# A change to a kernel

A Trainium2 kernel in Tile. Each change is traced through the code before it is run; then its result is given, and at the end why.

## The inputs

From the reference program:

~~~python
kernel_name = 'mk_flamingo_gated_d2_seqx_r4_36c070'
~~~

The reference program's inputs, by name, type and shape:

~~~text
x: float32 [8, 256, 512]
ctx_2048: float32 [8, 256, 512]
g_xattn: float32 [2]
g_ffn: float32 [2]
L0_ffn_w_gate_up: float32 [4096, 512]
L0_ffn_w_proj: float32 [512, 2048]
L1_xattn_q_w: float32 [512, 512]
L1_xattn_q_b: float32 [512]
L1_xattn_k_w: float32 [512, 512]
L1_xattn_k_b: float32 [512]
L1_xattn_v_w: float32 [512, 512]
L1_xattn_v_b: float32 [512]
L1_xattn_k_img_w: float32 [512, 512]
L1_xattn_k_img_b: float32 [512]
L1_xattn_v_img_w: float32 [512, 512]
L1_xattn_v_img_b: float32 [512]
L1_xattn_o_w: float32 [512, 512]
L1_xattn_o_b: float32 [512]
L1_xattn_norm_q_w: float32 [512]
L1_xattn_norm_k_w: float32 [512]
L1_xattn_norm_k_img_w: float32 [512]
L1_ffn_w_norm: float32 [512]
L1_ffn_w_gv: float32 [4096, 512]
L1_ffn_w_out: float32 [512, 2048]
~~~

## The kernel

This version passes the check below. Parts that the changes do not touch are left out, as marked.

~~~python
import math
from contextlib import ExitStack
import concourse.bass as bass
import concourse.tile as tile
from concourse import mybir
from concourse.masks import make_identity
from concourse._compat import with_exitstack
F32 = mybir.dt.float32
F16 = mybir.dt.float16
BF = mybir.dt.bfloat16
F8 = mybir.dt.float8e4
U8 = mybir.dt.uint8
AF = mybir.ActivationFunctionType
ALU = mybir.AluOpType
AX = mybir.AxisListType
PSUM = bass.MemoryType.PSUM
DRAM = bass.MemoryType.DRAM
P = 128
B, S, D = 8, 256, 512
NT = B * S // P
NH, HD = 16, 32
DC = D // P
HID = 4 * D
HC = HID // P
GROUP = 64
LN_EPS = 1e-5
MAGIC = 12582912.0
MIN_SCALE = 172 * 2.0**-34
QW = 1024
UP0 = 2.0**10
H0 = 2.0**-21
GATE0 = UP0 * D * 129 / 128
TOP = 60000.0
NEVER = -1e30
MP = 3
LAG = 3
AHEAD0 = 1
YB = 4
SR = 8
@with_exitstack
def flamingo_kernel(
    ctx: ExitStack,
    tc: tile.TileContext,
    x: bass.AP,
    cx: bass.AP,
    cxT: bass.AP,
    g_xattn: bass.AP,
    g_ffn: bass.AP,
    guT: bass.AP,
    projT: bass.AP,
    q_wT: bass.AP,
    k_wT: bass.AP,
    v_wT: bass.AP,
    o_wT: bass.AP,
    q_b: bass.AP,
    k_b: bass.AP,
    v_b: bass.AP,
    o_b: bass.AP,
    nq_w: bass.AP,
    nk_w: bass.AP,
    n_w: bass.AP,
# ... lines 62 to 64 left out
):
    nc = tc.nc
    xf = x.rearrange("b s d -> (b s) d")
    of = out.rearrange("b s d -> (b s) d")
    const = ctx.enter_context(tc.tile_pool(name="const", bufs=1))
    small = ctx.enter_context(tc.tile_pool(name="small", bufs=4))
    att = ctx.enter_context(tc.tile_pool(name="att", bufs=2))
    dram = ctx.enter_context(tc.tile_pool(name="dram", bufs=1, space=DRAM))
    ps = ctx.enter_context(tc.tile_pool(name="ps", bufs=1, space=PSUM))
    part_ps = {}
    def bank(tag, shape=(P, 512), dtype=F32, name=None):
        pool, n = part_ps[tag]
        return pool.tile(list(shape), dtype, tag=tag, name=name or tag, bufs=n)
    def banks(stack, name, **tags):
        pool = stack.enter_context(
            tc.tile_pool(name=name, bufs=1, space=PSUM, reuse_waits="tile")
        )
        part_ps.clear()
        part_ps.update({tag: (pool, n) for tag, n in tags.items()})
    def pair(shape, dtype=F32, name="s"):
        return ps.tile(list(shape), dtype, tag="s", name=name, bufs=2)
    xs = {}
    stage = {}
    def reach(i, n):
        assert stage.get(i, 0) == n - 1, (i, n)
        stage[i] = n
    def want(i, n):
        assert stage.get(i, 0) == n, (i, n)
    def load_x(i, pool):
        xs[i] = pool.tile([P, D], F32, tag=f"x{i}", name=f"x{i}", bufs=1)
        nc.sync.dma_start(out=xs[i], in_=xf[i * P : (i + 1) * P, :])
    gates = const.tile([P, 4], F32, name="gates")
    nc.scalar.dma_start(out=gates[:, 0:2], in_=g_xattn.partition_broadcast(P))
    nc.scalar.dma_start(out=gates[:, 2:4], in_=g_ffn.partition_broadcast(P))
    tg = const.tile([P, 4], F32, name="tg")
    nc.scalar.activation(tg, gates, AF.Tanh)
    hid = const.tile([P, 3], F32, name="hid")
    ident = const.tile([P, P], F32, name="ident")
    make_identity(nc, ident)
    ident_b = const.tile([P, P], BF, name="ident_b")
    make_identity(nc, ident_b)
    ones = const.tile([P, HD], F32, name="ones")
    nc.gpsimd.memset(ones, 1.0)
    row1 = const.tile([1, P], F32, name="row1")
    nc.gpsimd.memset(row1, 1.0)
    junk = const.tile([P, D], BF, name="junk")
    mhalf = const.tile([P, 4], F32, name="mhalf")
    nc.gpsimd.memset(mhalf, -0.5)
    blk = const.tile([P, P], BF, name="blk")
# ... lines 114 to 116 left out
    chosen = const.tile([P, DC], F32, name="chosen")
    nc.vector.tensor_reduce(
        chosen,
        ident.rearrange("p (r k g) -> p g r k", r=4, g=DC)[:, :, :, 0:MP],
        AX.XY,
        ALU.add,
    )
    sel = const.tile([P, DC, P], BF, name="sel")
    for g in range(DC):
        nc.vector.tensor_copy(sel[:, g, :], chosen[:, g : g + 1].broadcast_to([P, P]))
    pick = const.tile([P, DC, HD], F32, name="pick")
    nc.gpsimd.memset(pick, 0.0)
    for g in range(DC):
        nc.gpsimd.memset(pick[:, g, SR * g : SR * (g + 1)], 1.0)
    own = const.tile([P, HD], F32, name="own")
    nc.vector.tensor_reduce(own, ident.rearrange("p (r c) -> p c r", r=4), AX.X, ALU.add)
    def masks(name, sign, free):
        t = const.tile([P, 4, HD], F32, tag="mask_t", name="mask_t")
        nc.gpsimd.memset(t, NEVER)
        for base, step, mult in ((0, -HD, 1), (HD - 1, HD, -1)):
            nc.gpsimd.affine_select(
                out=t, in_=t, compare_op=ALU.is_ge, fill=0.0, base=base,
                pattern=[[step, 4], [0, HD]], channel_multiplier=mult,
            )
        nc.gpsimd.affine_select(
            out=t, in_=t, compare_op=ALU.is_ge, fill=0.0, base=-1,
            pattern=[[sign * HD, 4], [sign, HD]], channel_multiplier=-sign,
        )
        moving = const.tile([P, HD], F32, tag="mask_m", name="mask_m")
        nc.vector.tensor_reduce(moving, t.rearrange("p r c -> p c r"), AX.X, ALU.add)
        rest = const.tile([P, 1], F32, tag="mask_r", name="mask_r")
        nc.vector.tensor_scalar_mul(rest, own[:, free : free + 1], NEVER)
        out = const.tile([P, HD], BF, name=f"{name}_m")
        nc.vector.tensor_scalar_add(out, moving, rest)
        fixed = const.tile([P, 4, P], BF, name=f"{name}_f")
        nc.gpsimd.memset(fixed, 0.0)
        kept = slice(0, free) if free else slice(1, HD)
        for i in range(4):
            nc.vector.tensor_copy(fixed[:, i, HD * i + kept.start : HD * i + kept.stop], own[:, kept])
            far = slice(0, HD * i) if free else slice(HD * (i + 1), P)
            n = far.stop - far.start
            if n:
                nc.vector.tensor_copy(fixed[:, i, far], own[:, free : free + 1].broadcast_to([P, n]))
        return fixed, out
    mask_q = masks("mask_q", 1, HD - 1)
    mask_k = masks("mask_k", -1, 0)
    mz = []
    for k in range(2):
        mz.append(const.tile([P, 2, P], BF, name=f"mz{k}"))
        nc.gpsimd.memset(mz[k], 0.0)
    class Tensor:
        held = False
        last = None
        def kept(self, ins):
            if self.held:
                self.last = behind(ins, self.last)
            return ins
        def matmul(self, *args, **kwargs):
            return self.kept(nc.tensor.matmul(*args, **kwargs))
        def transpose(self, *args, **kwargs):
            return self.kept(nc.tensor.transpose(*args, **kwargs))
    pe = Tensor()
    exp = [None]
    def rsqrt(src, n, mult, add):
        t = small.tile([P, 4], F32, tag="rs_t", name="rs_t")
        nc.vector.tensor_scalar(t[:, :n], src, mult, add, ALU.mult, ALU.add)
        r = small.tile([P, 4], F32, tag="rs_r", name="rs_r")
        nc.gpsimd.tensor_tensor(r[:, :n], t[:, :n], mhalf[:, :n], ALU.pow)
        return r
    def moments(tiles):
        mv = small.tile([P, 2, 2], F32, tag="ln_mv", name="ln_mv")
        for i, t in enumerate(tiles):
            st = small.tile([P, 6], F32, tag="ln_st", name="ln_st")
            nc.vector.bn_stats(st, t)
            nc.vector.bn_aggr(mv[:, i, :], st)
        return mv
    def layernorm(tiles, pool, tag, square=1.0):
        n = len(tiles)
        mv = moments(tiles)
        nc.vector.tensor_scalar_mul(mv[:, :n, 0], mv[:, :n, 0], -1.0)
        r = rsqrt(mv[:, :n, 1], n, square, square * LN_EPS)
        ys = []
        for i, t in enumerate(tiles):
            y = pool.tile([P, D], F32, tag=tag, name=tag, bufs=YB)
            nc.gpsimd.tensor_scalar(y, t, mv[:, i, 0:1], r[:, i : i + 1], ALU.add, ALU.mult)
            ys.append(y)
        return ys
    def elementwise(engine, dst, a, b, op):
        (nc.vector if engine == "V" else nc.gpsimd).tensor_tensor(dst, a, b, op)
    def behind(ins, last):
        if last is not None:
            tc.add_manual_dep(
                ins.ins,
                last.ins.name,
                mybir.DependencyInfo(mybir.DependencyClass.NoSync, mybir.DependencyReason.DATA),
                reason="behind",
            )
        return ins
    class Row:
        last = None
        def matmul(self, *args, **kwargs):
            self.last = behind(pe.matmul(*args, **kwargs), self.last)
    def diagonal(s):
        return s.rearrange("p (b k) -> p b k", b=2)[:, :, 0:P]
    def masked(row, s, fixed, moving):
        for i in range(4):
            for r in HEADS:
                rows = slice(HD * r, HD * (r + 1))
                row.matmul(
                    diagonal(s[r // 2][:, r % 2, :])[:, :, HD * i : HD * (i + 1)],
                    lhsT=fixed[rows, i, :],
                    rhs=moving[rows].unsqueeze(1).broadcast_to([HD, 2, HD]),
                    start=(i == 0),
                    stop=False,
                    skip_group_check=True,
                )
    HEADS = (2, 3, 0, 1)
    def turned(srcs, dst):
        t = pair((P, 2, DC, P), name="turned")
        for i, src in enumerate(srcs):
            for c in range(DC):
                pe.transpose(t[:, i, c, :], src[:, c * P : (c + 1) * P], ident)
        nc.scalar.copy(dst.rearrange("p c (i t) -> p i c t", i=2), t)
    def linear(dst, srcT, i, w):
        for c in range(DC):
            pe.matmul(
                dst,
                lhsT=srcT[:, c, i * P : (i + 1) * P],
                rhs=w(c),
                start=(c == 0),
                stop=(c == DC - 1),
            )
    class Attention:
        n = 0
        def __init__(self, b):
            self.b = b
            self.done_steps = 0
            self.mz = mz[Attention.n % 2]
            Attention.n += 1
        def counted(self, first, steps):
            def run(f, n):
                assert self.done_steps == n, ("order", n)
                f()
                self.done_steps += 1
            return [lambda f=f, n=n: run(f, n) for n, f in enumerate(steps, first)]
        def new(self, tag, shape, dtype=F32, bufs=2):
            return att.tile([P, *shape], dtype, tag=tag, name=tag, bufs=bufs)
        def scores(self, g):
            if g == 0:
                self.nm = small.tile([P, 4, 2, DC], F32, tag="nm", name="nm", bufs=2)
            qT, kT = self.qT, self.kT
            s = [pair((P, 2, 512)) for _ in range(2)]
            at = (0, P if self.causal else S)
            to = (P if self.causal else S, S)
            row = Row()
            if self.causal:
                masked(row, s, *mask_q)
            for qb in range(2):
                for r in HEADS:
                    rows = slice(HD * r, HD * (r + 1))
                    row.matmul(
                        s[r // 2][:, r % 2, at[qb] : at[qb] + to[qb]],
                        lhsT=qT[rows, g, qb * P : (qb + 1) * P],
                        rhs=kT[rows, g, 0 : to[qb]],
                        start=not self.causal,
                        stop=True,
                        skip_group_check=self.causal,
                    )
            for j in (1, 0):
                nm = self.nm[:, 2 * j : 2 * j + 2, :, g]
                if self.causal:
                    for qb in range(2):
                        nc.vector.tensor_reduce(
                            nm[:, :, qb],
                            s[j][:, :, at[qb] : at[qb] + to[qb]],
                            AX.X,
                            ALU.max,
                            negate=True,
                        )
                else:
                    nc.vector.tensor_reduce(
                        nm, s[j].rearrange("p r (q k) -> p r q k", q=2), AX.X, ALU.max, negate=True
                    )
        def parts(self):
            part = self.mz.rearrange("p q (r k g) -> p k r q g", r=4, g=DC)
            rest = small.tile([P, 4, 2, DC], F32, tag="nmr", name="nmr", bufs=2)
            src = self.nm
            for k in range(MP):
                for q in range(2):
                    if k + 1 < MP:
# ... lines 307 to 311 left out
                        )
                    else:
                        nc.gpsimd.tensor_scalar(
                            part[:, k, :, q], src[:, :, q], 1.0, 0.0, ALU.mult, ALU.add
                        )
                src = rest
        def shift(self):
            t = pair((P, 2, P), BF, name="nt")
            for q in range(2):
                pe.transpose(t[:, q, :], self.mz[:, q, :], ident_b)
            self.nT = self.new("nT", [S], BF)
            nc.vector.tensor_copy(self.nT, t.rearrange("p q t -> p (q t)"))
        def exps(self, g):
            qT, kT, nT = self.qT, self.kT, self.nT
            s = [pair((P, 2, 512)) for _ in range(2)]
            at = (0, S)
            q0 = (0, P if self.causal else 0)
            row = Row()
            if self.causal:
                masked(row, s, *mask_k)
            for kb in range(2):
                w = S - q0[kb]
                for r in HEADS:
                    rows = slice(HD * r, HD * (r + 1))
                    row.matmul(
                        s[r // 2][:, r % 2, at[kb] : at[kb] + w],
                        lhsT=kT[rows, g, kb * P : (kb + 1) * P],
                        rhs=qT[rows, g, q0[kb] : S],
                        start=not self.causal,
                        stop=False,
                        skip_group_check=self.causal,
                    )
                for r in HEADS:
                    rows = slice(HD * r, HD * (r + 1))
                    row.matmul(
                        s[r // 2][:, r % 2, at[kb] : at[kb] + w],
                        lhsT=sel[rows, g, :],
                        rhs=nT[rows, q0[kb] : S],
                        start=False,
                        stop=True,
                        skip_group_check=self.causal,
                    )
            n = at[1] + S - q0[1]
            self.p = [self.new("p", [2, n], bufs=4) for _ in range(2)]
            for j in (1, 0):
                exp[0] = nc.scalar.activation(self.p[j], s[j][:, :, 0:n], AF.Exp)
            self.at, self.q0 = at, q0
        def weigh(self, g, p):
            at, q0 = self.at, self.q0
            o = bank("o", (P, 2, S))
            for k in range(2):
                for kb in range(2):
                    for r in range(4):
                        h = 4 * g + r
                        pe.matmul(
                            o[HD * r : HD * (r + 1), k, q0[kb] : S],
                            lhsT=pick[:, g, :] if k else self.v[:, kb, h * HD : (h + 1) * HD],
                            rhs=p[r // 2][:, r % 2, at[kb] : at[kb] + S - q0[kb]],
                            start=(kb == 0),
                            stop=(kb == 1),
                            skip_group_check=self.causal,
                        )
            if g == 0:
                self.oT = self.new("oT", [DC + 2, S], bufs=1)
                self.sums = self.oT[:, DC, :]
            behind = DC + (g > 0)
            nc.scalar.copy(self.oT[:, g : behind + 1 : behind - g], o)
            if g > 0:
                nc.gpsimd.tensor_tensor(self.sums, self.sums, self.oT[:, behind, :], ALU.add)
        def looks(self):
            return self.counted(
                self.nready,
                [*(lambda g=g: self.scores(g) for g in range(DC)), self.parts, self.shift],
            )
        def weighs(self, late=False):
            def exps(g):
                self.exps(g)
                ps[g] = self.p
            ps = {}
            steps = [lambda: exps(0)]
            for g in range(DC):
                if g + 1 < DC:
                    steps.append(lambda g=g: exps(g + 1))
                steps.append(lambda g=g: self.weigh(g, ps.pop(g)))
            if late:
                steps[5:7] = steps[6], steps[5]
            return self.counted(self.nready + DC + 2, steps)
        def finish(self, steps):
            return self.counted(self.nready + 3 * DC + 2, steps)
    class Attention0(Attention):
        causal = True
        nready = 3
        def ready(self):
            def load():
                self.kT = self.new("kT", [DC, S])
                nc.sync.dma_start(out=self.kT, in_=cxT[self.b].rearrange("(c p) s -> p c s", p=P))
                self.v = self.new("v", [2, D])
                nc.sync.dma_start(out=self.v, in_=cx[self.b].rearrange("(k p) d -> p k d", p=P))
            def norm():
                rows = [xs[2 * self.b], xs[2 * self.b + 1]]
                self.y = layernorm(rows, att, "y", float(HD))
            def turn():
                self.qT = self.new("qT", [DC, S])
                turned(self.y, self.qT)
            return self.counted(0, [load, norm, turn])
        def done(self):
            def add():
                t = pair((P, 2, D), name="back")
                sums = bank("o", (P, 2, P), name="sums")
                for i in range(2):
                    rows = slice(i * P, (i + 1) * P)
                    for c in range(DC):
                        pe.transpose(
                            t[:, i, c * P : (c + 1) * P], self.oT[:, c, rows], ident
                        )
                    pe.transpose(sums[:, i, :], self.sums[:, rows], ident)
                inv = small.tile([P, 2, DC, 4], F32, tag="inv", name="inv", bufs=2)
                nc.vector.reciprocal(
                    inv, sums.rearrange("p i (r g e) -> p i g r e", r=4, g=DC)[:, :, :, :, 0]
                )
                for i in range(2):
                    xt = xs[2 * self.b + i]
                    w = self.oT[:, 2 * i : 2 * i + 2, :].rearrange("p c t -> p (c t)")
                    nc.vector.tensor_tensor(
                        w.rearrange("p (h c) -> p h c", h=NH),
                        t[:, i, :].rearrange("p (h c) -> p h c", h=NH),
                        inv[:, i].rearrange("p g r -> p (g r)").unsqueeze(2).broadcast_to([P, NH, HD]),
                        ALU.mult,
                    )
                    nc.vector.scalar_tensor_tensor(
                        xt, w, tg[:, 0:1], xt, ALU.mult, ALU.add
                    )
                    reach(2 * self.b + i, 1)
            return self.finish([add])
    def load_w(pool, name, wT):
        w = pool.tile([P, DC, D], F32, tag=f"w{name}", name=f"w{name}", bufs=1)
        nc.sync.dma_start(out=w, in_=wT.rearrange("(c p) o -> p c o", p=P))
        return w
    def load_row(pool, name, row, tag=None, bufs=1):
        t = pool.tile([P, D], F32, tag=tag or f"r{name}", name=f"r{name}", bufs=bufs)
        nc.scalar.dma_start(out=t, in_=row.partition_broadcast(P))
        return t
    def timeline(*jobs):
        steps = []
        for j, (a, z, job) in enumerate(jobs):
            steps += [(a + (z - a) * (n + 0.5) / len(job), j, step) for n, step in enumerate(job)]
        for _, _, step in sorted(steps, key=lambda e: e[:2]):
            step()
    def at(b, *steps):
        return [(b + n / 16, b + n / 16, [step]) for n, step in steps]
    kd1 = [dram.tile([P, DC * S], F32, name=f"kd1_{b}") for b in range(B)]
    vd1 = [dram.tile([P, 2 * D], F32, name=f"vd1_{b}") for b in range(B)]
    gvq = [[dram.tile([P, HID], U8, name=f"gvq{c}{k}") for k in range(2)] for c in range(DC)]
    outq = [dram.tile([P, 4 * D], U8, name=f"outq{c}") for c in range(4)]
    x0 = ctx.enter_context(tc.tile_pool(name="x0", bufs=1))
    w0ctx = ExitStack()
    w0p = w0ctx.enter_context(tc.tile_pool(name="w0", bufs=1))
    wpr = [w0p.tile([P, 2 * D], BF, tag=f"pr{c}", name=f"pr{c}") for c in range(HC // 2)]
    wgu = [w0p.tile([P, 2 * HID], BF, tag=f"gu{c}", name=f"gu{c}") for c in range(DC)]
    f0 = w0ctx.enter_context(tc.tile_pool(name="f0", bufs=2))
# ... lines 472 to 480 left out
    NGU = 2 * HID * DC // D
    smax = w0p.tile([P, D], BF, name="smax")
    nc.gpsimd.memset(smax, 0.0)
    def scale0():
        top = small.tile([P, 2], F32, tag="top", name="top")
        nc.vector.tensor_reduce(top[:, 0:1], smax, AX.X, ALU.max)
        t = bank("mean", (P, P), name="top_t")
        pe.transpose(t[0:1, :], top[:, 0:1], ident)
        nc.vector.tensor_reduce(top[0:1, 1:2], t[0:1, :], AX.X, ALU.max)
        nc.vector.tensor_scalar(top[0:1, 1:2], top[0:1, 1:2], GATE0 * (2 / TOP) ** 0.5, None, ALU.mult)
        nc.vector.tensor_tensor(top[0:1, 1:2], top[0:1, 1:2], top[0:1, 1:2], ALU.mult)
        t = bank("mean", (P, 1), name="top_b")
        pe.matmul(t, lhsT=row1, rhs=top[0:1, 1:2], start=True, stop=True)
        nc.vector.reciprocal(hid[:, 0:1], t)
        nc.vector.tensor_scalar(hid[:, 1:2], t, H0, None, ALU.mult)
        nc.vector.tensor_tensor(hid[:, 2:3], hid[:, 1:2], tg[:, 2:3], ALU.mult)
    ws = {}
    AHEAD = 2
    def load0(u, work):
        if u < len(units0):
            ws[u] = work.tile([P, D], F32, tag="w", name="w", bufs=3)
            nc.sync.dma_start(out=ws[u], in_=units0[u][0])
    def quantize0(u, work):
        load0(u + AHEAD, work)
        w, dst = ws.pop(u), units0[u][1]
        a, sign, s, m = (
            work.tile([P, D], BF, tag=tag, name=tag, bufs=4) for tag in ("a", "sg", "s", "m")
# ... lines 508 to 510 left out
        mean = bank("mean")
        pe.matmul(mean, lhsT=blk, rhs=a, start=True, stop=True)
        nc.scalar.copy(s, mean)
        nc.vector.tensor_scalar_max(s, s, MIN_SCALE)
# ... lines 515 to 521 left out
    def normed(src, w, bias, nw, dst, pool, tag, out2):
        st = {}
        def first(i):
            if i == 0:
                st["ss"] = small.tile([P, 2], F32, tag="ss", name="ss")
                st["t"] = []
                st["out"] = out2()
            t = pool.tile([P, D], F32, tag=tag, name="lin", bufs=YB if tag == "y" else 2)
            out = st["out"](i)
            linear(out, src(), i, w)
            nc.vector.tensor_tensor(t, out, bias(), ALU.add)
            nc.scalar.activation(junk, t, AF.Square, accum_out=st["ss"][:, i : i + 1])
            st["t"].append(t)
        def scale():
            r = rsqrt(st["ss"], 2, 1.0 / D, 1e-6)
            for i, t in enumerate(st["t"]):
                if nw is None:
                    nc.gpsimd.tensor_scalar(t, t, r[:, i : i + 1], 0.0, ALU.mult, ALU.add)
                else:
                    nc.vector.scalar_tensor_tensor(t, t, r[:, i : i + 1], nw(), ALU.mult, ALU.mult)
        def turn():
            turned(st["t"], dst())
        return [lambda: first(0), lambda: first(1), scale, turn]
    def lin_banks():
        t = [bank("lin"), None]
        def get(i):
            if t[i] is None:
                t[i] = bank("lin")
            return t[i]
        return get
    def lin_out():
        if "py" in part_ps:
            return lambda i: bank("py", name="lin")
        t = pair((P, 2, D), name="lin2")
        return lambda i: t[:, i, :]
    def keys_values(b, prep):
        st = {}
        def load():
            st["cT"] = prep.tile([P, DC, S], F32, tag="cT", name="cT", bufs=2)
            nc.sync.dma_start(out=st["cT"], in_=cxT[b].rearrange("(c p) s -> p c s", p=P))
        def new_keys():
            st["k"] = prep.tile([P, DC, S], F32, tag="k1", name="k1", bufs=1)
            return st["k"]
        def store():
            nc.sync.dma_start(out=kd1[b], in_=st["k"].rearrange("p c t -> p (c t)"))
        def values(kb):
            if kb == 0:
                st["v"] = prep.tile([P, 2, D], F32, tag="v1", name="v1", bufs=1)
            pl = bank("lin")
            linear(pl, st["cT"], kb, lambda c: wv[:, c, :])
            nc.vector.tensor_tensor(st["v"][:, kb, :], pl, rvb, ALU.add)
            if kb == 1:
                nc.sync.dma_start(out=vd1[b], in_=st["v"].rearrange("p k d -> p (k d)"))
        keys = normed(
            lambda: st["cT"], lambda c: wk[c], lambda: rkb, None, new_keys, prep, "lin", lin_banks
        )
        return [load, *keys, store, lambda: values(0), lambda: values(1)]
    att0 = [Attention0(b) for b in range(B)]
    with ExitStack() as part:
        banks(part, "ps0", o=1, mean=1, lin=2)
        prep = part.enter_context(tc.tile_pool(name="prep", bufs=1, side="right"))
        kv = [step for b in range(B) for step in keys_values(b, prep)]
        wk = [prep.tile([P, D], F32, tag=f"wk{c}", name=f"wk{c}") for c in range(DC)]
# ... lines 585 to 594 left out
        load_x(3, x0)
        a, z = att0[0], att0[1]
        timeline(
            (0.0, 0.6, [lambda u=u: quantize0(u, prep) for u in range(len(units0))]),
            (0.7, 0.7, [scale0]),
            (0.0, 0.9, kv[1:]),
            (0.02, 0.1, a.ready()),
            (0.12, 0.3, a.looks()),
            (0.3, 0.6, a.weighs()),
            (0.6, 0.65, a.done()),
            (0.4, 0.5, z.ready()),
            (0.62, 0.8, z.looks()),
            (0.85, 1.0, z.weighs()),
        )
    block = {}
    class Feed0:
        def __init__(self, b):
            self.b = b
            self.hs = {}
            self.acc = [None, None]
        def ready(self):
            def norm():
                rows = [xs[2 * self.b], xs[2 * self.b + 1]]
                want(2 * self.b, 1)
                want(2 * self.b + 1, 1)
                self.y = layernorm(rows, att, "y", UP0**-2)
            def turn():
                self.xT = f0.tile([P, 2, 2 * DC, P], F16, tag="xT", name="xT", bufs=2)
                for i, y in enumerate(self.y):
                    pp = f0.tile([P, 2, D], F16, tag="yp", name="yp", bufs=1)
                    nc.scalar.copy(pp[:, 0], y)
                    nc.vector.tensor_tensor(pp[:, 1], y, pp[:, 0], ALU.subtract)
                    nc.sync.dma_start(
                        out=self.xT[:, i], in_=pp.rearrange("p h d -> p (h d)"), transpose=True
                    )
            return [norm, turn]
        def hidden(self, i, c):
            if c == 0:
                self.acc[i] = f0.tile([P, 2, P], F32, tag="acc", name="acc", bufs=2)
            gu = bank("gu", (P, 2, 2, P))
            for k in range(2):
                for half in range(2):
                    j = k * HID + (2 * c + half) * P
                    for dc in range(DC):
                        for part in range(2):
                            pe.matmul(
                                gu[:, k, half, :],
                                lhsT=wgu[dc][:, j : j + P],
                                rhs=self.xT[:, i, part * DC + dc, :],
                                start=(dc == 0 and part == 0),
                                stop=(dc == DC - 1 and part == 1),
                            )
            h = f0.tile([P, 2, P], F32, tag="h", name="h", bufs=3)
            block["A"] = nc.scalar.activation(h, gu[:, 0], AF.Tanh, scale=0.5 / UP0)
            nc.vector.scalar_tensor_tensor(h, h, 1.0, gu[:, 0], ALU.add, ALU.mult)
            nc.vector.scalar_tensor_tensor(h, h, hid[:, 0:1], gu[:, 1], ALU.mult, ALU.mult)
            hs = f0.tile([P, 2, 2, P], F16, tag="hs", name="hs", bufs=5)
            nc.scalar.copy(hs[:, 0], h)
            elementwise("VP"[c % 2], hs[:, 1], h, hs[:, 0], ALU.subtract)
            sq = self.acc[i] if c == 0 else h
            nc.scalar.activation(sq, h, AF.Square, scale=hid[:, 1:2])
            if c > 0:
                block["P"] = nc.gpsimd.tensor_tensor(self.acc[i], self.acc[i], sq, ALU.add)
            if c == HC // 2 - 1:
                acc = self.acc[i]
                nc.gpsimd.tensor_tensor(acc[:, 0], acc[:, 0], acc[:, 1], ALU.add)
            return hs
        def project(self, c, hs):
            if c == 0:
                self.ys = bank("y")
            for half in range(2):
                for part in range(2):
                    pe.matmul(
                        self.ys,
                        lhsT=hs[:, part, half, :],
                        rhs=wpr[c][:, half * D : (half + 1) * D],
                        start=(c == 0 and half == 0 and part == 0),
                        stop=(c == HC // 2 - 1 and half == 1 and part == 1),
                    )
        def step(self, n):
            if n < HC:
                self.hs[n] = self.hidden(n // 8, n % 8)
            n -= LAG
            if n >= 0:
                if n % 8 == 7 - AHEAD0:
                    self.factor(n // 8)
                self.project(n % 8, self.hs.pop(n))
                if n % 8 == 7:
                    self.add(n // 8)
        def factor(self, i):
            ssq = bank("o", (P, 1), name="ssq")
            pe.matmul(ssq, lhsT=self.acc[i][:, 0], rhs=ones[:, 0:1], start=True, stop=True)
            r = rsqrt(ssq, 1, 1.0 / HID, 2.0**-23)
            rg = small.tile([P, 1], F32, tag="rgf", name="rgf")
            nc.vector.tensor_tensor(rg, r[:, 0:1], hid[:, 2:3], ALU.mult)
            self.rg = rg
        def add(self, i):
            xt = xs[2 * self.b + i]
            nc.vector.scalar_tensor_tensor(xt, self.ys, self.rg, xt, ALU.mult, ALU.add)
            reach(2 * self.b + i, 2)
        def chunks(self):
            return [lambda n=n: self.step(n) for n in range(HC + LAG)]
    units1 = [
        (gvT[c * P : (c + 1) * P, j : j + QW], gvq[c][j // HID][:, j % HID : j % HID + QW], 0)
        for c in range(DC)
        for j in range(0, 2 * HID, QW)
    ] + [
        (
            outT[2 * c * P : 2 * (c + 1) * P, :].rearrange("(a p) d -> p a d", p=P),
# ... lines 704 to 709 left out
    l1sum = const.tile([P, n1], F32, name="l1sum")
    winv = const.tile([P, 2], F32, name="winv")
    wscale = const.tile([P, 2], F32, name="wscale")
    def load1(u):
        src = units1[u][0]
        w = q1.tile([P, QW], F32, tag="w1", name="w1", bufs=2)
        wv = w if len(src.shape) == 2 else w.rearrange("p (a d) -> p a d", d=D)
        nc.sync.dma_start(out=wv, in_=src)
        return w
    seen = [0, 0]
    left = []
    def measure1(u):
        seen[0] += 1
        w = load1(u)
        a = q1.tile([P, QW], BF, tag="q", name="a1", bufs=2)
        behind(nc.scalar.activation(a, w, AF.Abs, accum_out=l1sum[:, u : u + 1]), block["A"])
    def scales1():
        n = 2 * HID * DC // QW
        assert seen == [n1, 0]
        sums = small.tile([P, 2], F32, tag="wsum", name="wsum")
        nc.vector.tensor_reduce(sums[:, 0:1], l1sum[:, 0:n], AX.X, ALU.add)
        nc.vector.tensor_reduce(sums[:, 1:2], l1sum[:, n:], AX.X, ALU.add)
        total = bank("gu", (P, 2), name="total")
        square = q1.tile([P, P], F32, tag="q8", name="square", bufs=2)
        nc.gpsimd.memset(square, 1.0)
        pe.matmul(total, lhsT=square, rhs=sums, start=True, stop=True)
        for k, m in enumerate((2 * HID * D, HID * D)):
            nc.vector.tensor_scalar(
# ... lines 738 to 740 left out
    def quantize1(u):
        seen[1] += 1
        assert seen[0] == n1
        w = load1(u)
        _, dst, k = units1[u]
        ins = nc.gpsimd.tensor_scalar(w, w, wscale[:, k : k + 1], MAGIC, ALU.mult, ALU.add)
        behind(ins, block["P"])
        hold1()
        q = q1.tile([P, QW], BF, tag="q", name="q1", bufs=2)
        nc.gpsimd.tensor_scalar(q, w, 1.0, -MAGIC, ALU.mult, ALU.add)
        def hold():
            q8 = q1.tile([P, QW], F8, tag="q8", name="q8", bufs=2)
            nc.vector.tensor_scalar(q8, q, 1.0, -1.0, ALU.min, ALU.max, saturate=False)
            nc.sync.dma_start(out=dst, in_=q8.bitcast(U8))
        left.append(hold)
    def hold1():
        while left:
            left.pop()()
    class Attention1(Attention):
        causal = False
        nready = 7
        def ready(self):
            def norm():
                rows = [xs[2 * self.b], xs[2 * self.b + 1]]
                want(2 * self.b, 2)
                want(2 * self.b + 1, 2)
                self.y = layernorm(rows, att, "y")
            def turn():
                self.xT = x2.tile([P, DC, S], F32, tag="xT1", name="xT1", bufs=1)
                turned(self.y, self.xT)
            def load():
                self.kT = self.new("kT", [DC, S])
                nc.sync.dma_start(out=self.kT.rearrange("p c t -> p (c t)"), in_=kd1[self.b])
                self.v = self.new("v", [2, D])
                nc.sync.dma_start(out=self.v.rearrange("p k d -> p (k d)"), in_=vd1[self.b])
            def new_queries():
                self.qT = self.new("qT", [DC, S])
                return self.qT
            queries = normed(
                lambda: self.xT, lambda c: wq[:, c, :], lambda: rqb, lambda: rnq,
                new_queries, att, "y", lin_out,
            )
            return self.counted(0, [norm, turn, load, *queries])
        def done(self):
            def invert():
                nc.vector.reciprocal(self.oT[:, DC + 1, :], self.sums)
            def divide(k):
                w = bank(("o", "py")[k], (P, 2, S), name="inv")
                for j in range(2):
                    pe.matmul(
                        w[:, j, :],
                        lhsT=spread[:, 2 * k + j, :],
                        rhs=self.oT[:, DC + 1, :],
                        start=True,
                        stop=True,
                    )
                cols = self.oT[:, 2 * k : 2 * k + 2, :]
                nc.vector.tensor_tensor(cols, cols, w, ALU.mult)
            def add(i):
                xt = xs[2 * self.b + i]
                nc.gpsimd.tensor_tensor(xt, xt, rob, ALU.add)
                t = bank(("o", "py")[i], name="proj")
                linear(t, self.oT, i, lambda c: wo[:, c, :])
                nc.vector.scalar_tensor_tensor(xt, t, tg[:, 1:2], xt, ALU.mult, ALU.add)
                reach(2 * self.b + i, 3)
            return self.finish([invert, *(lambda f=f, k=k: f(k) for f in (divide, add) for k in range(2))])
    att1 = [Attention1(b) for b in range(B)]
    x2 = ctx.enter_context(tc.tile_pool(name="x2", bufs=1, side="right", reuse_waits="tile"))
    wq = load_w(x2, "q", q_wT)
    rqb = load_row(x2, "qb", q_b)
    rnq = load_row(x2, "nq", nq_w)
    rnk = load_row(att, "nk", nk_w, "y", YB)
    nc.vector.scalar_tensor_tensor(rnq, rnq, HD**-0.5, rnk, ALU.mult, ALU.mult)
    with ExitStack() as part:
        banks(part, "ps1", o=1, gu=2, y=1)
        q1 = part.enter_context(tc.tile_pool(name="q1", bufs=1, side="right", reuse_waits="tile"))
        feed0 = [Feed0(b) for b in range(B)]
        def rows(b):
            load_x(2 * b, x2)
            load_x(2 * b + 1, x2)
        jobs = [
            (0.5, 3.0, [lambda u=u: measure1(u) for u in range(n1)]),
            (3.05, 3.05, [scales1]),
            (3.1, 6.5, [lambda u=u: quantize1(u) for u in range(n1)]),
            (6.6, 6.6, [hold1]),
        ]
        jobs += at(0, *zip((-5.0, -4.0), feed0[0].ready()), (-4.5, *att0[1].done()))
        for b in range(B):
            jobs += at(b, *((k, step) for k, step in enumerate(feed0[b].chunks())))
            if b == 0:
                jobs += at(b, *zip((4.4, 5.4), feed0[1].ready()))
            elif b + 1 < B:
                jobs += at(b, *zip((12.4, 13.4), feed0[b + 1].ready()))
        for n, a in enumerate([*att0[2:], *att1[:2]]):
            if n < B - 2:
                jobs += at(n, (-11.0, lambda n=n: rows(n + 2)))
                jobs += at(n, *zip((-4.8, -2.4, 4.2 if n == 0 else 0.2), a.ready()))
            else:
                jobs += at(n, *zip((-9.6, -7.6, -4.8, -3.7, -2.6, -2.5, 0.2), a.ready()))
            jobs += at(n, *zip((*((5.4, 7.2) if n == 0 else (1.2, 5.2)), 9.2, 10.4, 10.8, 14.6), a.looks()))
            if a is not att1[1]:
                jobs += at(n, *zip((15.3, 18.2, 19.2, 20.2, 22.2, 23.2, 24.2, 25.2), a.weighs()))
            if n < B - 2:
                jobs += at(n, (27.7, *a.done()))
        pe.held = True
        timeline(*jobs)
    w0ctx.close()
    banks(ctx, "ps2", o=1, gu=2, py=1)
    w1p = ctx.enter_context(tc.tile_pool(name="w1", bufs=1, reuse_waits="tile"))
    wo = load_w(w1p, "o", o_wT)
    rob = load_row(w1p, "ob", o_b)
    nc.vector.tensor_scalar_mul(rob, rob, tg[:, 1:2])
    nw = load_row(w1p, "nw", n_w)
    wgv = [[w1p.tile([P, HID], F8, tag=f"gv{c}{k}", name=f"gv{c}{k}") for k in range(2)] for c in range(DC)]
    wout = [w1p.tile([P, 4, D], F8, tag=f"ou{c}", name=f"ou{c}") for c in range(4)]
    for c in range(DC):
        for k in range(2):
            nc.scalar.dma_start(out=wgv[c][k].bitcast(U8), in_=gvq[c][k])
    for c in range(4):
        nc.scalar.dma_start(out=wout[c].rearrange("p a d -> p (a d)").bitcast(U8), in_=outq[c])
    work = ctx.enter_context(tc.tile_pool(name="f1", bufs=2, reuse_waits="tile"))
    spread = w1p.tile([P, DC, P], F32, name="spread")
    for g in range(DC):
        nc.vector.tensor_copy(
            spread[:, g, :].rearrange("p (r c) -> p r c", r=4),
            ident.rearrange("p (r c) -> p r c", r=4)[:, :, SR * g : SR * g + 1].broadcast_to([P, 4, HD]),
        )
    whalf = w1p.tile([P, 1], F32, name="whalf")
    nc.vector.tensor_scalar_mul(whalf, winv[:, 0:1], 0.5)
    magic = w1p.tile([P, 1], F32, name="magic")
    nc.gpsimd.memset(magic, MAGIC)
    def scale8(amax):
        inv = small.tile([P, 1], F32, tag="s8i", name="s8i")
        nc.vector.tensor_scalar(inv, amax, 1e-5, 1.0 / 127.0, ALU.max, ALU.mult)
        sc = small.tile([P, 1], F32, tag="s8", name="s8")
        nc.vector.reciprocal(sc, inv)
        return sc, inv
    class Feed1:
        def __init__(self, i):
            self.i = i
        def ready(self):
            def norm():
                xt = xs[self.i]
                want(self.i, 3)
                mv = moments([xt])
                m, var = mv[:, 0, 0:1], mv[:, 0, 1:2]
                r = rsqrt(var, 1, 1.0, LN_EPS)[:, 0:1]
                nc.vector.tensor_scalar_mul(m, m, -1.0)
                y = work.tile([P, D], F32, tag="yr", name="yr", bufs=2)
                nc.gpsimd.tensor_scalar(y, xt, m, r, ALU.add, ALU.mult)
                v2 = small.tile([P, 1], F32, tag="v2", name="v2")
                nc.vector.scalar_tensor_tensor(v2, r, r, var, ALU.mult, ALU.mult)
                r2 = rsqrt(v2, 1, 1.0, 1e-5)[:, 0:1]
                z = work.tile([P, D], F32, tag="z", name="z", bufs=2)
                nc.gpsimd.tensor_tensor(z, y, nw, ALU.mult)
                amax = small.tile([P, 1], F32, tag="amax", name="amax")
                nc.vector.tensor_reduce(amax, z, AX.X, ALU.max, apply_absolute_value=True)
                nc.vector.tensor_tensor(amax, amax, r2, ALU.mult)
                sc, inv = scale8(amax)
                nc.vector.tensor_tensor(sc, sc, r2, ALU.mult)
                self.zq = work.tile([P, D], BF, tag="zq", name="zq", bufs=2)
                nc.vector.tensor_scalar(z, z, sc, MAGIC, ALU.mult, ALU.add)
                nc.vector.tensor_scalar_add(self.zq, z, -MAGIC)
                nc.gpsimd.tensor_scalar(y, y, tg[:, 3:4], 0.0, ALU.mult, ALU.add)
                nc.gpsimd.tensor_tensor(xt, xt, y, ALU.add)
                self.back = small.tile([P, 3], F32, tag="back", name="back")
                back = self.back
                nc.gpsimd.tensor_tensor(back[:, 0:1], inv, winv[:, 0:1], ALU.mult)
                nc.gpsimd.tensor_tensor(back[:, 1:2], inv, whalf, ALU.mult)
                nc.gpsimd.tensor_tensor(back[:, 2:3], back[:, 0:1], back[:, 1:2], ALU.mult)
            def turn():
                self.zT = work.tile([P, DC, P], BF, tag="zT", name="zT", bufs=3)
                nc.sync.dma_start(out=self.zT, in_=self.zq, transpose=True)
            return [norm, turn]
        def glu(self, k):
            if k == 0:
                self.u = work.tile([P, HID], F32, tag="u", name="u", bufs=2)
                self.amax = small.tile([P, HID // S // 2], F32, tag="umax", name="umax")
            if k % 2 == 0:
                self.gv = work.tile([P, 2, 2, S], F32, tag="gv", name="gv", bufs=2)
            gu = bank("gu", (P, 2, S))
            for half in range(2):
                for c in range(DC):
                    pe.matmul(
                        gu[:, half, :],
                        lhsT=self.zT[:, c, :],
# ... lines 927 to 931 left out
            if k % 2:
                g, v = (self.gv[:, half].rearrange("p k s -> p (k s)") for half in range(2))
                t = work.tile([P, 2 * S], F32, tag="t1", name="t1", bufs=2)
                nc.scalar.activation(t, g, AF.Tanh, scale=self.back[:, 1:2])
                nc.vector.scalar_tensor_tensor(t, t, 1.0, g, ALU.add, ALU.mult)
                cols = self.u[:, (k - 1) * S : (k + 1) * S]
# ... lines 938 to 941 left out
        def glus(self):
            return [lambda k=k: self.glu(k) for k in range(HID // S)]
        def scale(self):
            amax = small.tile([P, 1], F32, tag="amax", name="amax")
            nc.vector.tensor_reduce(amax, self.amax, AX.X, ALU.max)
            nc.vector.tensor_tensor(amax, amax, self.back[:, 2:3], ALU.mult)
            sc, self.inv = scale8(amax)
            nc.vector.tensor_tensor(sc, sc, self.back[:, 2:3], ALU.mult)
            self.uq = work.tile([P, HID], BF, tag="uq", name="uq", bufs=1)
            return sc
        def product(self, py, c):
            pe.matmul(
                py,
                lhsT=self.uT[:, c, :],
                rhs=wout[c // 4][:, c % 4, :],
                start=(c == 0),
                stop=(c == HC - 1),
            )
        def store(self, py):
            g = small.tile([P, 1], F32, tag="g3", name="g3")
            nc.vector.tensor_scalar(g, self.inv, winv[:, 1:2], tg[:, 3:4], ALU.mult, ALU.mult)
            xt, i = xs[self.i], self.i
            nc.vector.scalar_tensor_tensor(xt, py, g, xt, ALU.mult, ALU.add)
            nc.sync.dma_start(out=of[i * P : (i + 1) * P, :], in_=xt)
        def done(self):
            def quantize():
                sc = self.scale()
                for k in range(2):
                    cols = slice(k * 1024, (k + 1) * 1024)
                    u = self.u[:, cols]
                    behind(nc.scalar.activation(u, u, AF.Identity, bias=magic, scale=sc), exp[0])
                    nc.gpsimd.tensor_scalar(self.uq[:, cols], u, 1.0, -MAGIC, ALU.mult, ALU.add)
            def turn(k):
                if k == 0:
                    self.uT = work.tile([P, HC, P], BF, tag="uT", name="uT", bufs=2)
                nc.sync.dma_start(
                    out=self.uT[:, 8 * k : 8 * (k + 1), :],
                    in_=self.uq[:, 8 * k * P : 8 * (k + 1) * P],
                    transpose=True,
                )
            def project(k):
                if k == 0:
                    self.py = bank(("o", "py")[self.i % 2], name="py")
                for c in range(8 * k, 8 * (k + 1)):
                    self.product(self.py, c)
                if k:
                    self.store(self.py)
            return [quantize, *(lambda f=f, k=k: f(k) for f in (turn, project) for k in range(2))]
        def last(self):
            sc = self.scale()
            self.uT = work.tile([P, HC, P], BF, tag="uT", name="uT", bufs=2)
# ... lines 993 to 1009 left out
    jobs = []
# ... lines 1011 to 1035 left out
_PLAIN = {
# ... lines 1037 to 1048 left out
_TURNED = {
# ... lines 1050 to 1059 left out
def kernel(**inputs):
# ... lines 1061 to 1067 left out
    for name, of in (_PLAIN | _TURNED).items():
# ... lines 1069 to 1073 left out
        args[name] = nc.dram_tensor(
            f"in_{name}_dram", a.shape, _mybir.dt.from_np(a.dtype), kind="ExternalInput"
        ).ap()
    args["out"] = nc.dram_tensor("out_0_dram", (B, S, D), F32, kind="ExternalOutput").ap()
# ... lines 1078 to 1082 left out
~~~

## The check

Each version is built for the chip and then run in the instruction-level simulator with its race detector on. The run must end, and the outputs must be finite and agree with the reference within bounds. A version can fail by a data race, a semaphore race, a deadlock, NaN or inf, wrong values, a read of memory that it has not written, or a refusal by the build. The simulator fills memory that was never written with NaN and refuses most reads of bytes that still belong to an earlier tile. Tile gives a tile its slot at its first write; tiles of one tag take their slots in the order in which the code first writes them, while other ready work may be reordered; a deadlock over slots is found when the kernel is built.

## Change 1, to the kernel above

~~~diff
--- before.py
+++ after.py
@@ -34,7 +34,6 @@
 NEVER = -1e30
 MP = 3
 LAG = 3
-AHEAD0 = 1
 YB = 4
 SR = 8
 @with_exitstack
@@ -415,34 +414,37 @@
                 turned(self.y, self.qT)
             return self.counted(0, [load, norm, turn])
         def done(self):
-            def add():
-                t = pair((P, 2, D), name="back")
+            st = {}
+            def divide():
                 sums = bank("o", (P, 2, P), name="sums")
                 for i in range(2):
-                    rows = slice(i * P, (i + 1) * P)
-                    for c in range(DC):
-                        pe.transpose(
-                            t[:, i, c * P : (c + 1) * P], self.oT[:, c, rows], ident
-                        )
-                    pe.transpose(sums[:, i, :], self.sums[:, rows], ident)
-                inv = small.tile([P, 2, DC, 4], F32, tag="inv", name="inv", bufs=2)
+                    pe.transpose(sums[:, i, :], self.sums[:, i * P : (i + 1) * P], ident)
+                st["inv"] = small.tile([P, 2, DC, 4], F32, tag="inv", name="inv", bufs=2)
                 nc.vector.reciprocal(
-                    inv, sums.rearrange("p i (r g e) -> p i g r e", r=4, g=DC)[:, :, :, :, 0]
+                    st["inv"], sums.rearrange("p i (r g e) -> p i g r e", r=4, g=DC)[:, :, :, :, 0]
                 )
-                for i in range(2):
-                    xt = xs[2 * self.b + i]
-                    w = self.oT[:, 2 * i : 2 * i + 2, :].rearrange("p c t -> p (c t)")
-                    nc.vector.tensor_tensor(
-                        w.rearrange("p (h c) -> p h c", h=NH),
-                        t[:, i, :].rearrange("p (h c) -> p h c", h=NH),
-                        inv[:, i].rearrange("p g r -> p (g r)").unsqueeze(2).broadcast_to([P, NH, HD]),
-                        ALU.mult,
+            def add(i):
+                if i == 0:
+                    st["t"] = pair((P, 2, D), name="back")
+                t = st["t"]
+                for c in range(DC):
+                    pe.transpose(
+                        t[:, i, c * P : (c + 1) * P], self.oT[:, c, i * P : (i + 1) * P], ident
                     )
-                    nc.vector.scalar_tensor_tensor(
-                        xt, w, tg[:, 0:1], xt, ALU.mult, ALU.add
-                    )
-                    reach(2 * self.b + i, 1)
-            return self.finish([add])
+                if i == 0:
+                    divide()
+                inv = st["inv"]
+                xt = xs[2 * self.b + i]
+                w = att.tile([P, D], F32, tag="y", name="w", bufs=YB)
+                nc.vector.tensor_tensor(
+                    w.rearrange("p (h c) -> p h c", h=NH),
+                    t[:, i, :].rearrange("p (h c) -> p h c", h=NH),
+                    inv[:, i].rearrange("p g r -> p (g r)").unsqueeze(2).broadcast_to([P, NH, HD]),
+                    ALU.mult,
+                )
+                nc.vector.scalar_tensor_tensor(xt, w, tg[:, 0:1], xt, ALU.mult, ALU.add)
+                reach(2 * self.b + i, 1)
+            return self.finish([lambda: add(0), lambda: add(1)])
     def load_w(pool, name, wT):
         w = pool.tile([P, DC, D], F32, tag=f"w{name}", name=f"w{name}", bufs=1)
         nc.sync.dma_start(out=w, in_=wT.rearrange("(c p) o -> p c o", p=P))
@@ -676,7 +678,7 @@
                 self.hs[n] = self.hidden(n // 8, n % 8)
             n -= LAG
             if n >= 0:
-                if n % 8 == 7 - AHEAD0:
+                if n % 8 == 7:
                     self.factor(n // 8)
                 self.project(n % 8, self.hs.pop(n))
                 if n % 8 == 7:
@@ -824,24 +826,24 @@
             (3.1, 6.5, [lambda u=u: quantize1(u) for u in range(n1)]),
             (6.6, 6.6, [hold1]),
         ]
-        jobs += at(0, *zip((-5.0, -4.0), feed0[0].ready()), (-4.5, *att0[1].done()))
+        jobs += at(0, *zip((-5.0, -4.0), feed0[0].ready()), *zip((-4.5, -4.4), att0[1].done()))
         for b in range(B):
             jobs += at(b, *((k, step) for k, step in enumerate(feed0[b].chunks())))
             if b == 0:
                 jobs += at(b, *zip((4.4, 5.4), feed0[1].ready()))
             elif b + 1 < B:
-                jobs += at(b, *zip((12.4, 13.4), feed0[b + 1].ready()))
+                jobs += at(b, *zip((11.7, 12.7), feed0[b + 1].ready()))
         for n, a in enumerate([*att0[2:], *att1[:2]]):
             if n < B - 2:
                 jobs += at(n, (-11.0, lambda n=n: rows(n + 2)))
-                jobs += at(n, *zip((-4.8, -2.4, 4.2 if n == 0 else 0.2), a.ready()))
+                jobs += at(n, *zip((-4.8, -2.4, 4.2 if n == 0 else 1.2), a.ready()))
             else:
-                jobs += at(n, *zip((-9.6, -7.6, -4.8, -3.7, -2.6, -2.5, 0.2), a.ready()))
-            jobs += at(n, *zip((*((5.4, 7.2) if n == 0 else (1.2, 5.2)), 9.2, 10.4, 10.8, 14.6), a.looks()))
+                jobs += at(n, *zip((-9.6, -7.6, -4.8, -3.3, -2.4, -2.3, 1.2), a.ready()))
+            jobs += at(n, *zip((*((5.4, 7.2) if n == 0 else (3.3, 6.2)), 9.3, 12.4, 12.6, 14.6), a.looks()))
             if a is not att1[1]:
-                jobs += at(n, *zip((15.3, 18.2, 19.2, 20.2, 22.2, 23.2, 24.2, 25.2), a.weighs()))
+                jobs += at(n, *zip((15.3, 18.2, 19.2, 20.2, 21.2, 23.2, 24.2, 25.2), a.weighs()))
             if n < B - 2:
-                jobs += at(n, (27.7, *a.done()))
+                jobs += at(n, *zip((26.6, 27.6), a.done()))
         pe.held = True
         timeline(*jobs)
     w0ctx.close()
~~~

### Trace

1. The diff, hunk by hunk.
- Constants: `AHEAD0` goes.
- `Attention0.done`: one step `add` becomes `add(0)` and `add(1)`. `t` (tag "s", 2 slots) lives across both. `sums` (tag "o") and `inv` are made in `divide`. The product `w` moves from `oT` columns to an `att` tile of tag "y", YB=4, [P, D] F32.
- `Feed0.step`: `factor` runs at n%8==7 instead of 6. It touches `acc`, a bank "o" and `rg`.
- Second timeline: done times -4.5/-4.4 and 26.6/27.6; feed ready 11.7/12.7; attention ready, looks and weighs shifted.

2. `AHEAD0`: the only printed use was `7 - AHEAD0`, and it is rewritten. The first timeline is not edited, but `a.done()` there now has two entries.

3. Does the step count hold? `finish` starts at nready+3*DC+2 = 3+14 = 17. Ready gives 3, looks 6, weighs 8, which is 17. `add(0)` expects 17 and `add(1)` 18. The order assertion holds if the times ascend. `reach(2b+i, 1)` is called once per row.

4. Operands of the new `add`. `w` is a fresh SBUF F32 tile, written whole by the `tensor_tensor` (16x32 = 512 columns) and then read by `scalar_tensor_tensor`. `t` is the only PSUM input of the first; `inv` is SBUF. Both ops are on VectorE, which the Trainium skill's PSUM page allows with one PSUM tensor input. `inv` is written by `reciprocal` in `divide` during `add(0)`, before either read. The transposes write F32 blocks of `t[:, i]`: i=0 fills one 2 KiB bank and i=1 the other. Nothing accumulates there, so a flag clear in bank 0 loses nothing.

5. Is `oT` (bufs=1) kept long enough? The old code overwrote it with `w`; now it is only read. The last read is `add(1)` at 27.6 sixteenths after base n. The next `oT` is first written by the next `weigh(0)` at 16+19.2 = 35.2. In the first part the next one comes after 0.85. Tile's release covers all accessors.

6. First timeline. `a.done()` over (0.6, 0.65): `add(0)` at 0.6+0.05*0.5/2 = 0.6125, `add(1)` at 0.6+0.05*1.5/2 = 0.6375. `z.looks()` over (0.62, 0.8) has 6 entries, the first at 0.62+0.18*0.5/6 = 0.635. So `z.scores(0)` falls between the two halves. The old single step sat at 0.625, ahead of it. The last `weighs` entry of `a` is at 0.3+0.3*7.5/8 = 0.581, earlier.

7. Does that lock the "s" slots? `t` holds one slot until the reads in `add(1)`. `scores(0)` wants two: HEADS is (2, 3, 0, 1), so `s[1]` is first written and takes the other slot, then `s[0]` must wait for `t`. The wait is a cycle only if `add(1)` waits for the scores. Its transposes write an already allocated `t` and read `oT`; they take no new "s" tile. `Row` chains only the matmuls of that row. `pe.held` is False here, because `pe.held = True` is set just before the second `timeline`, so `kept` adds no edge. The transposes are ready work which may go ahead of the blocked row. `w` for i=1 needs a "y" slot: the earlier tiles are a's two (read by a's turn), z's two (turn at about 0.483) and `w` of i=0, none held by scores. No edge closes a cycle.

8. The same question with PE held in code order. In sixteenths relative to base n, `t` lives from 26.6 to 27.6. The next attention's scores are at 19.3, 22.2, 25.3 and 28.4, its shift at 30.6. Own exps are at 15.3, 18.2, 20.2, 23.2. No "s" tile opens inside. The `att0[1].done` pair at -4.5/-4.4 has nothing between.

9. `att1` also uses pairs. For n=6: turn 88.4, lin2 from 92.7 to 93.6, queries turn 97.2. n=4 done is 90.6/91.6; n=5 scores are 89.3 and 92.4, shift 94.6. lin2's span is free of others. For n=7: turn 104.4, lin2 108.7 to 109.6; n=5 done is 106.6/107.6; n=6 scores are 105.3 and 108.4, shift 110.6. Free again.

10. "y" slots in code order. Start: `rnk` is already consumed by VectorE, then feed0[0] norm takes 2 at -5, `w` at -4.5 and `w` at -4.4, turn at -4, att0[2] norm at -2.4, its turn 4.2, feed0[1] norm 4.4. Middle: `w` 26.6, `w` 27.6, feed norm 27.7 (2), turn 28.7, att norm 29.6 (2), turn 33.2. Late: `w` 90.6 and 91.6, feed norm 91.7 (2), feed turn nominally 92.7, first0 nominally 92.7, first1 93.6, turn 97.2. Whichever way that tie falls, at most three are live. Each `w` dies within its own step, so no fifth live tile appears.

11. Stage assertions. `att0[n+2]` reaches stage 1 at 16n+27.6; feed0[n+2] norm is at 16(n+1)+11.7 = 16n+27.7. For the last, n=5: 107.6 before 107.7. For feed0[1]: -4.4 before 4.4. att1[0] wants stage 2 of rows 0 and 1 at 86.4, given by chunk 18; att1[1] at 102.4 wants feed0[1], done at 34. All assertions hold.

12. Shifted readiness. n=0: turn 4.2 before scores 5.4. Others: turn 1.2 before 3.3. Looks 3.3, 6.2, 9.3, 12.4, parts 12.6, shift 14.6, then exps 15.3, ascending. For weighs, `p` has 4 slots: exps 15.3 and 18.2 fill them, weigh0 19.2 frees two for exps 20.2, weigh1 21.2 frees two for 23.2. `kT` and `v` have 2 slots: the load of n+2 at 27.2 follows the last reads of n at 23.2 and 25.2. `qT` of n+2 comes at 33.2.

13. `factor` is later: chunks 10 and 18. `acc` has 2 slots. acc[0] of the next block is written at 16 and needs the slot read at 10; acc[1] at 24 needs the one read at 18. `add` follows `factor` in the same step, so `self.rg` is the right value. Bank "o" opens at 10 and 18 and is read straight away by `rsqrt`. `sums` at 26.6 follows ssq at 26 and weigh3 at 25.2, each with its reader already issued. The next bank "y" opens at chunk 11, after the `add` at 10 has read the old one. Would PE order and the single "o" bank cross? Their readers on ScalarE and VectorE depend only on earlier PE work.

14. No fault follows from the printed lines. The riskiest new access is `t` held over `z.scores(0)` in the first timeline. It closes because `pe.held = True` comes later and `add(1)` has no edge from the scores row. The forecast is that the build finds no cycle and the arithmetic matches the old one. The remaining doubt is how the scheduler treats that blocked row.

Verdict before the run: it passes the check (chance of passing: 86 in 100).

### Result

The version passed the check. It also gave the right result on a Trainium2 chip.

## Why change 1 passed

A near version deadlocked:

~~~text
DeadlockException: Deadlock detected!
Tile kT_10571 (needed by I-10572, InstDMACopy from kernel.py::775) is waiting for a slot of tag 'kT' (without tag= or offset=, a tile's tag is its name) of pool 'att' (bufs=2); all of that tag's slots are held by kT_8060, kT_9342.
Tile v_10573 (needed by I-10574, InstDMACopy from kernel.py::777) is waiting for a slot of tag 'v' (without tag= or offset=, a tile's tag is its name) of pool 'att' (bufs=2); all of that tag's slots are held by v_8062, v_9344.
[cut]
~~~

From that version to this one:

~~~diff
--- before.py
+++ after.py
@@ -839,5 +839,5 @@
                 jobs += at(n, *zip((-4.8, -2.4, 4.2 if n == 0 else 1.2), a.ready()))
             else:
-                jobs += at(n, *zip((-9.6, -7.6, -4.8, -3.7, -2.6, -2.5, 1.2), a.ready()))
+                jobs += at(n, *zip((-9.6, -7.6, -4.8, -3.3, -2.4, -2.3, 1.2), a.ready()))
             jobs += at(n, *zip((*((5.4, 7.2) if n == 0 else (3.3, 6.2)), 9.3, 12.4, 12.6, 14.6), a.looks()))
             if a is not att1[1]:
~~~

The place that could break most easily is the "s" pair that `lin_out` opens in `first(0)` and that `first(1)` must finish. `bufs=2`, `scores` needs both slots, and under `pe.held = True` all PE work follows code order.

Here, for n=6, `scores(3)` of n=5 stands at 80+12.4 = 92.4. `first(0)` is at 96-3.3 = 92.7, `first(1)` at 93.6 and shift at 94.6. Nothing else opens an "s" tile between the two halves. n=7 is alike: 108.4, then 108.7 and 109.6.

The near version had -3.7 and -2.6, so `first(0)` at 92.3, `scores(3)` at 92.4, `first(1)` at 93.4. The scores then wait for the slot that holds `lin2`. Its release needs `first(1)`'s matmuls, which `behind` puts after those scores: a cycle.

The printed part of the message names only `kT` and `v`. Likely these are follow-on waits: att1[1]'s load, with the slots held by n=5, whose `scores(3)` and later reads never run, and by n=6. The printed part does not name the "s" pair. The deciding rule comes from the code: two "s" slots plus held PE order.

The trace in hindsight. Step 9 decided it: it placed `lin2` at 92.7 to 93.6 after the scores at 92.4, and at 108.7 to 109.6 after 108.4, the very order that the near version breaks. Step 14 instead called the first timeline's `t` the riskiest access; the pass settles that its overlap with `z.scores(0)` (0.635, between 0.6125 and 0.6375) builds, as step 7 argued from `pe.held` still being False. The pass also settles step 13's open question about the "o" bank and PE order. Step 7 rests partly on how the scheduler treats a blocked row, which the code does not print.

To carry over. When step times are shifted in a timeline whose PE work is held in code order, list every opening and last use of each two-slot PSUM tag, and check that no step needing both slots falls between the two halves of a tile filled in two steps.
